# A change to a kernel

A Trainium2 kernel in raw Bass. Each change is traced through the code before it is run; then its result is given, and at the end why.

## The inputs

From the reference program:

~~~python
kernel_name = 'mk_adaln_attn_ffn_d1_seqx_r4_40bc87'
~~~

The reference program's inputs, by name, type and shape:

~~~text
x: float32 [64, 64, 1024]
cond_128: float32 [64, 128]
fside_S_0: float32 [64]
L0_cond_W0: float32 [128, 128]
L0_cond_b0: float32 [128]
L0_cond_W1: float32 [128, 128]
L0_cond_b1: float32 [128]
L0_cond_W2: float32 [128, 8]
L0_cond_b2: float32 [8]
L0_cond_weight: float32 [8, 64, 64, 1]
L0_cond_bias_k: float32 [8, 64]
L0_attn_Wq: float32 [1024, 32, 32]
L0_attn_bq: float32 [32, 32]
L0_attn_Wk: float32 [1024, 32, 1]
L0_attn_bk: float32 [32, 1]
L0_attn_Wv: float32 [1024, 32, 1]
L0_attn_bv: float32 [32, 1]
L0_cond2_weight: float32 [64, 16, 9]
L0_cond2_c_weight: float32 [64, 128]
L0_ffn_packed_weight: uint8 [512, 1024]
L0_ffn_scale: float32 []
L0_ffn_zero_point: float32 []
L0_ffn_bias: float32 [1024]
~~~

## The kernel

This version passes the check below.

~~~python
import concourse.bass as bass
from concourse import mybir
from contextlib import ExitStack
F32 = mybir.dt.float32
F32R = mybir.dt.float32r
I32 = mybir.dt.int32
U8 = mybir.dt.uint8
ALU = mybir.AluOpType
ACT = mybir.ActivationFunctionType
AX = mybir.AxisListType
P = 128
B, S, D = 64, 64, 1024
DH, NH = 32, 32
KE = 8
R = D // P
G, CG = 4, 16
TAPS, PAD = 9, 4
UB = 4
TU = 2
UT = UB * S
NU = B // UB
NT = NU * TU
SLOTS = 16
W3 = 3 * DH
COLS = 1 + G * UB * (P + 1)
HALF = D // 2
ZLIM = 1000.0
NX = 5
COLS_AT = {"cond": (0, B), "w0": (B, P), "w1": (B + P, P), "w2": (B + 2 * P, KE), "b0": (B + 2 * P + KE, 1),
           "b1": (B + 2 * P + KE + 1, 1), "cbias": (B + 2 * P + KE + 2, G), "part": (B + 2 * P + KE + 2 + G, 1)}
NCOLS = B + 2 * P + KE + 3 + G
ROW_AT = {"scale": 0, "zero": 1, "b2": 2, "bk": 2 + KE, "bv": 2 + KE + DH}
NROW = 2 + KE + 2 * DH
def block_program(nc, x, cols, row, mix_w, wq, bq, wkv, conv_w, ctx_w, packed_t, ffn_bias, out):
    ctx = ExitStack()
    with ctx:
        def sb(name, shape, dt=F32):
            return ctx.enter_context(nc.sbuf_tensor(name, shape, dt))
        def ps(name):
            return ctx.enter_context(nc.psum_tensor(name, [P, 512], F32))
        def sem(name):
            return ctx.enter_context(nc.semaphore(name))
        x_nat = sb("x_nat", [P, NX, TU, D])
        x_t = sb("x_t", [P, TU, R, P])
        x1_p = sb("x1_p", [P, TU, R, P])
        x_c = sb("x_c", [P, UB * G, P])
        w3 = sb("w3", [P, R, W3])
        z_sb = sb("z_sb", [P, TU, W3])
        qkv_bias = sb("qkv_bias", [P, TU, W3])
        qkv = sb("qkv", [P, TU, W3])
        prob = sb("prob", [P, TU, DH, DH])
        k_max = sb("k_max", [P, TU])
        k_min = sb("k_min", [P, TU])
        top = sb("top", [P, TU, DH])
        top2 = sb("top2", [P, TU, DH])
        den = sb("den", [P, TU, DH])
        rden = sb("rden", [P, TU, DH])
        num = sb("num", [P, TU, DH])
        o_sb = sb("o_sb", [P, TU, DH])
        c_in = sb("c_in", [P, 2, COLS], F32R)
        y_in = sb("y_in", [P, 2, COLS], F32R)
        c_hi, c_lo, y_hi, y_lo = c_in[:, 0, :], c_in[:, 1, :], y_in[:, 0, :], y_in[:, 1, :]
        u_sb = sb("u_sb", [P, 2, UB * P])
        u_hi = sb("u_hi", [P, 2, R, UT], F32R)
        u_lo = sb("u_lo", [P, 2, R, UT], F32R)
        w_ffn = sb("w_ffn", [P, R, D], F32R)
        cw_hi = sb("cw_hi", [P, 2, G, P], F32R)
        cw_lo = sb("cw_lo", [P, 2, G, P], F32R)
        mix_t = sb("mix_t", [P, NT, S])
        ffn_b = sb("ffn_b", [P, D])
        rest_hi = sb("rest_hi", [P, P], F32R)
        rest_lo = sb("rest_lo", [P, P], F32R)
        ident = sb("ident", [P, P])
        ones = sb("ones", [P, P])
        cols_sb = sb("cols_sb", [P, NCOLS])
        row_sb = sb("row_sb", [P, NROW])
        cond_sb, w0_sb, w1_sb, w2_sb, b0_sb, b1_sb, cbias_sb, part_sb = (
            cols_sb[:, at:at + n] for at, n in COLS_AT.values())
        sc = row_sb[:, 0:1]
        b2_sb = row_sb[0:B, ROW_AT["b2"]:ROW_AT["b2"] + KE]
        h_sb = sb("h_sb", [P, 2, B])
        att = sb("att", [B, 4, KE])
        att_s = sb("att_s", [B, 4])
        att_r = sb("att_r", [B, 3 * KE], F32R)
        att_t = sb("att_t", [3 * KE, B], F32R)
        mix_bias = sb("mix_bias", [P, NT])
        u_bias = sb("u_bias", [P, G, B])
        zp = sb("zp", [P, 5])
        zi = sb("zi", [P, 1], I32)
        flag = sb("flag", [1, 2], I32)
        bias3 = sb("bias3", [P, W3])
        col3 = sb("col3", [P, W3])
        cw = u_sb[:, :, :].rearrange("p y (g n) -> p y g n", g=G)
        def halves(t, rows):
            return t[rows, :, :, :].rearrange("p a b c -> p (a b c)")
        ew = slice(0, 3 * KE)
        mixw = halves(prob, ew), halves(x1_p, ew)
        mixw_hi = (u_hi[ew, 0, :, :].rearrange("k r t -> k (r t)"), u_hi[ew, 1, :, :].rearrange("k r t -> k (r t)"))
        mixw_r = (u_lo[ew, 0, :, :].rearrange("k r t -> k (r t)"), u_lo[ew, 1, :, :].rearrange("k r t -> k (r t)"))
        mixed = halves(prob, slice(0, B)), halves(x1_p, slice(0, B))
        packed = x_c[:, G:3 * G, :].rearrange("p n m -> p (n m)").bitcast(U8).rearrange("p (r n) -> p r n", n=HALF)
        low4 = x_nat[:, 4, 0, :].bitcast(U8).rearrange("p (r n) -> p r n", n=HALF)
        ctx_sb = x_c[:, 0:G, :]
        bq_tmp = ffn_b[:, :].rearrange("p (d h) -> p d h", h=NH)
        mixb_sb = qkv[0:2 * KE, :, :].rearrange("k t w -> k (t w)")[:, 0:P]
        p_z, p_sm, p_conv, p_ut = (ps(n) for n in ("p_z", "p_sm", "p_conv", "p_ut"))
        p_xt = [ps("p_xt0"), ps("p_xt1")]
        p_f = [ps("p_f0"), ps("p_f1")]
        p_mixed = [p_f[0], p_f[1], p_ut, p_z]
        mixed_dram = nc.dram_tensor("mixed_dram", [B, S * S], F32).ap()
        x1_dram = nc.dram_tensor("x1_dram", [B * S, R, P], F32).ap()
        s_small = sem("s_small")
        s_small2 = sem("s_small2")
        s_wq = [sem(f"s_wq{i}") for i in range(4)]
        s_wkv = sem("s_wkv")
        s_mw = [sem(f"s_mw{j}") for j in range(2)]
        s_pk = sem("s_pk")
        s_cw = sem("s_cw")
        s_x = [sem(f"s_xload{i}") for i in range(NX)]
        s_out = [sem(f"s_out{i}") for i in range(NX)]
        s_yd = [sem(f"s_yd{g}") for g in range(G)]
        s_pool0 = sem("s_pool0")
        s_pe0 = sem("s_pe0")
        s_act0 = sem("s_act0")
        s_mwh = sem("s_mwh")
        s_mwr = sem("s_mwr")
        s_att = sem("s_att")
        s_mixb = sem("s_mixb")
        s_zp = sem("s_zp")
        s_flag = sem("s_flag")
        s_rest = sem("s_rest")
        s_nib = sem("s_nib")
        s_col = sem("s_col")
        s_ub = sem("s_ub")
        s_mixed = sem("s_mixed")
        s_mixedc = sem("s_mixedc")
        s_mixedd = sem("s_mixedd")
        s_mixt = sem("s_mixt")
        s_bq = sem("s_bq")
        s_bqr = sem("s_bqr")
        s_ffb = sem("s_ffb")
        s_w3 = sem("s_w3")
        s_wf = sem("s_wf")
        s_xt = sem("s_xt")
        s_xtc = sem("s_xtc")
        s_z = sem("s_z")
        s_zc = sem("s_zc")
        s_mix = sem("s_mix")
        s_qb = sem("s_qb")
        s_qkv = sem("s_qkv")
        s_top = sem("s_top")
        s_score = sem("s_score")
        s_sub = sem("s_sub")
        s_exp = sem("s_exp")
        s_den = sem("s_den")
        s_pv = sem("s_pv")
        s_num = sem("s_num")
        s_rden = sem("s_rden")
        s_o = sem("s_o")
        s_x1 = sem("s_x1")
        s_x1p = sem("s_x1p")
        s_xb = sem("s_xb")
        s_x1s = [sem(f"s_x1s{t}") for t in range(TU)]
        s_xc = sem("s_xc")
        s_x2h = sem("s_x2h")
        s_x2l = sem("s_x2l")
        s_conv = sem("s_conv")
        s_u = sem("s_u")
        s_ut = sem("s_ut")
        s_uth = sem("s_uth")
        s_utl = sem("s_utl")
        s_f = sem("s_f")
        s_res = sem("s_res")
        block = ctx.enter_context(nc.Block())
        def xbuf(u):
            return x_nat[:, u % NX, :, :]
        def col(g, n):
            return 1 + (g * UB + n) * (P + 1)
        def runs(t, g):
            return t[:, col(g, 0):col(g, 0) + UB * (P + 1)].rearrange("p (n c) -> p n c", c=P + 1)[:, :, 0:P]
        def ut_view(t, u, g):
            v = t[:, u % 2, :, :].rearrange("p r (n c) -> p n r c", n=UB)
            return v[:, :, :, g * CG:(g + 1) * CG]
        N_SMALL, N_SMALL2 = 3, 1
        N_CW = 2 * R
        NI = NU + 4
        XT_SLOT = (0, 1, 2, 3)
        Z_SLOT = (4, 6)
        MIX_SLOT = (7, 8)
        TOP_SLOT = 8
        SCORE_SLOT = (9, 11)
        SUB_SLOT = (10, 12)
        EXP_SLOT = (11, 13)
        DEN_SLOT = (12, 14)
        PV_SLOT = (13, 15)
        NUM_SLOT = (15, 16)
        O_SLOT = (16, 17)
        X1_SLOT = (1, 2)
        X1P_SLOT = (3, 4)
        XC_SLOT = 5
        X2_SLOT = (10, 11, 13, 14)
        BIAS_SLOT = 4
        CONV_SLOT = (0, 3, 6, 9)
        UT_SLOT = (2, 5, 8, 11)
        FINISH_SLOT = (4, 8, 12)
        CONVERT_SLOT = (7, 15)
        AHEAD = 9
        XT_AHEAD = (9, 10, 12, 13)
        Z_AHEAD = (12, 14)
        EXP0_SLOT = (8, 11)
        X20_SLOT = (12, 13, 14, 15)
        CONV0_SLOT = (0, 1, 2, 3)
        UT0_SLOT = (2, 3, 4, 5)
        def conv_bank(c, g):
            return p_f[0] if c == 0 and g % 2 else p_conv
        def x2_slots(b):
            return X20_SLOT if b == 0 else X2_SLOT
        def stage_a(i, slot):
            if slot >= AHEAD:
                return (i + 1, XT_AHEAD, Z_AHEAD) if i < 2 else (i, (), ())
            return (i, (), ()) if i in (1, 2) or i >= NU else (i, XT_SLOT, Z_SLOT)
        def stage_c(c):
            return ((), ()) if not 0 <= c < NU else (CONV0_SLOT, UT0_SLOT) if c == 0 else (CONV_SLOT, UT_SLOT)
        @block.sync
        def _(eng):
            def load_x(u):
                if u >= NX:
                    eng.wait_ge(s_out[u % NX], 32 * (u // NX))
                for t in range(TU):
                    row = (u * TU + t) * P
                    eng.dma_start(x_nat[:, u % NX, t, :], x[row:row + P, :]).then_inc(s_x[u % NX], 16)
            def store(d, t):
                eng.wait_ge(s_res, 4 * d + 2 * t + 2)
                row = (d * TU + t) * P
                eng.dma_start(out[row:row + P, :], x_nat[:, d % NX, t, :]).then_inc(s_out[d % NX], 16)
            eng.dma_start(cols_sb[:, :], cols).then_inc(s_small, 16)
            eng.dma_start(row_sb[:, :], row.broadcast_to([P, NROW])).then_inc(s_small, 16)
            for j in range(2):
                eng.dma_start(mixw[j], mix_w[:, P + 2048 * j:P + 2048 * j + 2048]).then_inc(s_mw[j], 16)
            eng.dma_start(mixb_sb, mix_w[0:2 * KE, 0:P]).then_inc(s_small, 16)
            load_x(0)
            for c in range(4):
                eng.dma_start(x_nat[:, 1 + c, :, :], wq[:, 2 * c:2 * c + 2, :]).then_inc(s_wq[c], 16)
            for j, src in enumerate(mixed):
                eng.wait_ge(s_mixedc, 4 * (j + 1))
                eng.dma_start(mixed_dram[:, 2048 * j:2048 * j + 2048], src).then_inc(s_mixedd, 16)
            eng.wait_ge(s_mixedd, 32)
            for h in range(2):
                eng.dma_start(mix_t[h * S:h * S + S, :, :],
                              mixed_dram.rearrange("(t h) (i s) -> h i t s", h=2, i=S)[h]).then_inc(s_mixt, 16)
            for u in (1, 2):
                eng.wait_ge(s_w3, u)
                load_x(u)
            eng.wait_ge(s_bqr, 1)
            eng.dma_start(ffn_b[:, :], ffn_bias.broadcast_to([P, D])).then_inc(s_ffb, 16)
            for i in range(NI):
                a, b, d = i, i - 1, i - 3
                for slot in range(SLOTS):
                    if slot == 2 and 0 <= d - 1 < NU:
                        store(d - 1, 1)
                    if slot == 2 and a >= 1 and 3 <= a + 1 < NU:
                        if a + 1 < NX:
                            eng.wait_ge(s_w3, a + 1)
                        if a + 1 == NX - 1:
                            eng.wait_ge(s_wf, 1)
                        load_x(a + 1)
                    if 0 <= b < NU and slot in X1P_SLOT:
                        t = X1P_SLOT.index(slot)
                        eng.wait_ge(s_x1p, TU * b + t + 1)
                        at = (b * TU + t) * P
                        eng.dma_start(x1_dram[at:at + P], x1_p[:, t, :, :]).then_inc(s_x1s[t], 16)
                    if 0 <= b < NU and slot == XC_SLOT:
                        for t in range(TU):
                            eng.wait_ge(s_x1s[t], 16 * (b + 1))
                        if b == 0:
                            eng.wait_ge(s_ub, 1)
                            eng.wait_ge(s_wf, 2)
                        if b:
                            eng.wait_ge(s_x2l, G * b)
                        for r in range(R):
                            eng.dma_start(x_c[r * CG:(r + 1) * CG, :, :],
                                          x1_dram[b * UT:(b + 1) * UT, r, :].rearrange("(n c) m -> c n m", c=CG)).then_inc(s_xc, 16)
                    if 0 <= b < NU and slot in x2_slots(b):
                        g = x2_slots(b).index(slot)
                        eng.wait_ge(s_x2h, G * b + g + 1)
                        eng.wait_ge(s_x2l, G * b + g + 1)
                        if b:
                            eng.wait_ge(s_conv, G * (b - 1) + g + 1)
                        c0, n = col(g, 0), UB * (P + 1) - 1
                        src, dst = c_in[:, :, :].bitcast(F32), y_in[:, :, :].bitcast(F32)
                        eng.dma_start(dst[0:64, :, c0:c0 + n], src[0:64, :, c0 + 1:c0 + 1 + n]).then_inc(s_yd[g], 16)
                        eng.dma_start(dst[64:P, :, c0:c0 + n], src[64:P, :, c0 - 1:c0 - 1 + n]).then_inc(s_yd[g], 16)
                    if 0 <= d < NU and slot == 9:
                        store(d, 0)
            for k in range(NX):
                eng.wait_ge(s_out[k], 32 * len(range(k, NU, NX)))
        @block.gpsimd
        def _(eng):
            eng.memset(ident[:, :], 0.0).then_inc(s_pool0, 1)
            eng.memset(u_sb[:, :, :], 0.0).then_inc(s_pool0, 1)
            eng.memset(ones[:, :], 1.0).then_inc(s_pool0, 1)
            eng.wait_ge(s_pool0, 3)
            eng.affine_select(out=ident[:, :], in_=ident[:, :], compare_op=ALU.not_equal, fill=1.0,
                              base=0, pattern=[[-1, P]], channel_multiplier=1).then_inc(s_pool0, 1)
            for t in (c_in, y_in):
                eng.memset(t[:, :, 0:COLS:P + 1].bitcast(F32), 0.0).then_inc(s_pool0, 1)
            for r in range(R):
                lo, hi = max(0, r - PAD), min(R - 1, r + PAD)
                eng.dma_start(cw[r * CG:(r + 1) * CG, 0, :, lo * CG:(hi + 1) * CG],
                              conv_w[:, :, (lo - r + PAD) * CG:(hi - r + PAD + 1) * CG]).then_inc(s_cw, 16)
                lo, hi, k = (r + PAD, R - 1, 0) if r < PAD else (0, r - PAD, 12 - r)
                eng.dma_start(cw[r * CG:(r + 1) * CG, 1, :, lo * CG:(hi + 1) * CG],
                              conv_w[:, :, k * CG:(k + hi - lo + 1) * CG]).then_inc(s_cw, 16)
            eng.wait_ge(s_cw, 16 * N_CW)
            eng.tensor_copy(cw_hi[:, :, :, :], cw).then_inc(s_pool0, 1)
            eng.wait_ge(s_pool0, 7)
            eng.tensor_tensor(cw_lo[:, :, :, :], cw, cw_hi[:, :, :, :].bitcast(F32), ALU.subtract).then_inc(s_pool0, 1)
            for i in range(NI):
                b = i - 1
                for slot in range(SLOTS):
                    if 0 <= b < NU and slot in X1_SLOT:
                        t = X1_SLOT.index(slot)
                        eng.wait_ge(s_o, TU * b + t + 1)
                        xv = xbuf(b)[:, t, :].rearrange("p (d h) -> p d h", h=NH)
                        eng.tensor_tensor(xv, xv, o_sb[:, t, :].unsqueeze(2).broadcast_to([P, DH, NH]), ALU.add).then_inc(s_x1, 1)
                    if 0 <= b < NU and slot == BIAS_SLOT:
                        if b == 0:
                            eng.wait_ge(s_ffb, 16)
                        eng.wait_ge(s_x1p, TU * (b + 1))
                        eng.tensor_tensor(xbuf(b), xbuf(b), ffn_b[:, :].unsqueeze(1).broadcast_to([P, TU, D]), ALU.add).then_inc(s_xb, 1)
                    if 0 <= b < NU and slot in x2_slots(b):
                        g = x2_slots(b).index(slot)
                        eng.wait_ge(s_x2h, G * b + g + 1)
                        eng.tensor_tensor(runs(c_lo, g), x_c[:, g::G, :], runs(c_hi, g).bitcast(F32), ALU.subtract).then_inc(s_x2l, 1)
        @block.scalar
        def _(eng):
            for n, bias in enumerate((b0_sb, b1_sb)):
                eng.wait_ge(s_pe0, n + 1)
                eng.activation(h_sb[:, n, :], p_sm[:, 64 * n:64 * n + 64], ACT.Gelu, bias=bias).then_inc(s_act0, 1)
            eng.wait_ge(s_att, 3)
            eng.activation(att[:, 1, :], att[:, 0, :], ACT.Exp, accum_out=att_s[:, 2:3]).then_inc(s_act0, 1)
            eng.dma_start(w3[:, :, DH:W3], wkv).then_inc(s_wkv, 16)
            eng.dma_start(bq_tmp, bq.broadcast_to([P, DH * NH]).rearrange("p (d h) -> p d h", h=NH)).then_inc(s_bq, 16)
            eng.dma_start(ctx_sb, ctx_w).then_inc(s_small2, 16)
            eng.dma_start(packed, packed_t).then_inc(s_pk, 16)
            for c in range(8):
                eng.wait_ge(s_mixed, c + 1)
                eng.activation(mixed[c // 4][:, 512 * (c % 4):512 * (c % 4) + 512], p_mixed[c % 4][0:B, :], ACT.Copy).then_inc(s_mixedc, 1)
            def convert_weights(half):
                eng.wait_ge(s_nib, half + 1)
                eng.activation(w_ffn[:, :, half:D:2], (low4, packed)[half], ACT.Identity, bias=zp[:, 4:5]).then_inc(s_wf, 1)
            def xt_copy(a, k):
                eng.wait_ge(s_xt, 4 * a + k + 1)
                t, r0 = k // 2, 4 * (k % 2)
                if a and k % 2 == 0:
                    eng.wait_ge(s_z, TU * (a - 1) + t + 1)
                eng.activation(x_t[:, t, r0:r0 + 4, :], p_xt[k % 2][:, :].rearrange("p (r t) -> p r t", t=P), ACT.Copy).then_inc(s_xtc, 1)
            def z_copy(a, t):
                eng.wait_ge(s_z, TU * a + t + 1)
                if a:
                    eng.wait_ge(s_mix, TU * (a - 1) + t + 1)
                eng.activation(z_sb[:, t, :], p_z[:, 0:W3], ACT.Copy).then_inc(s_zc, 1)
            def x1_permute(b, t):
                eng.wait_ge(s_x1, TU * b + t + 1)
                if b:
                    eng.wait_ge(s_x1s[t], 16 * b)
                eng.activation(x1_p[:, t, :, :], xbuf(b)[:, t, :].rearrange("p (m r) -> p r m", r=R), ACT.Copy).then_inc(s_x1p, 1)
            def x2_hi(b, g):
                eng.wait_ge(s_xc, 16 * R * (b + 1))
                if b:
                    eng.wait_ge(s_conv, G * (b - 1) + g + 1)
                eng.activation(runs(c_hi, g), x_c[:, g::G, :], ACT.Copy).then_inc(s_x2h, 1)
            def ut_hi(c, g):
                eng.wait_ge(s_ut, G * c + g + 1)
                if c >= 2:
                    eng.wait_ge(s_f, 4 * (c - 1))
                eng.activation(ut_view(u_hi, c, g),
                               p_ut[:, :].rearrange("p (n r c) -> p n r c", n=UB, r=R), ACT.Copy).then_inc(s_uth, 1)
            def u_copy(c, g):
                eng.wait_ge(s_conv, G * c + g + 1)
                if c or g >= 2:
                    eng.wait_ge(s_ut, G * c + g - 1)
                elif g == 0:
                    eng.wait_ge(s_ub, 1)
                for n in range(UB):
                    ins = eng.activation(u_sb[:, g % 2, n * P:(n + 1) * P], conv_bank(c, g)[:, n * P:(n + 1) * P], ACT.Identity,
                                         bias=u_bias[:, g, UB * c + n:UB * c + n + 1], scale=sc)
                ins.then_inc(s_u, 1)
            for i in range(NI):
                a, b, c = i, i - 1, i - 2
                for slot in range(SLOTS):
                    (xa, xt_slots, z_slots), (conv_slots, ut_slots) = stage_a(i, slot), stage_c(c)
                    if slot in conv_slots:
                        u_copy(c, conv_slots.index(slot))
                    if slot in xt_slots:
                        xt_copy(xa, xt_slots.index(slot))
                    if slot in ut_slots:
                        ut_hi(c, ut_slots.index(slot))
                    if 0 <= b < NU and slot in x2_slots(b):
                        x2_hi(b, x2_slots(b).index(slot))
                    if 0 <= b < NU and slot in X1P_SLOT:
                        x1_permute(b, X1P_SLOT.index(slot))
                    if slot in z_slots:
                        z_copy(xa, z_slots.index(slot))
                    exp_slots = EXP_SLOT if a > 1 else EXP0_SLOT
                    if a < NU and slot in exp_slots:
                        t = exp_slots.index(slot)
                        eng.wait_ge(s_sub, TU * a + t + 1)
                        flat = prob[:, t, :, :].rearrange("p d e -> p (d e)")
                        eng.activation(flat, flat, ACT.Exp, scale=float(DH) ** -0.5).then_inc(s_exp, 1)
                    if i == 0 and slot in CONVERT_SLOT:
                        convert_weights(CONVERT_SLOT.index(slot))
        @block.vector
        def _(eng):
            def chunk_sum(c):
                eng.wait_ge(s_wq[c], 16)
                eng.tensor_reduce(w3[:, 2 * c:2 * c + 2, 0:DH],
                                  x_nat[:, 1 + c, :, :].rearrange("p t (d h) -> p t d h", h=NH), AX.X, ALU.add).then_inc(s_w3, 1)
            for j in range(2):
                eng.wait_ge(s_mw[j], 16)
                eng.tensor_copy(mixw_hi[j], mixw[j]).then_inc(s_mwh, 1)
            eng.wait_ge(s_small, 16 * N_SMALL)
            for j in range(2):
                eng.wait_ge(s_mwh, j + 1)
                eng.scalar_tensor_tensor(out=mixw_r[j], in0=mixw_hi[j].bitcast(F32), scalar=part_sb[ew, :], in1=mixw[j],
                                         op0=ALU.mult, op1=ALU.add).then_inc(s_mwr, 1)
            eng.wait_ge(s_pe0, 3)
            eng.tensor_tensor(att[:, 0, :], p_sm[0:B, 128:128 + KE], b2_sb, ALU.add).then_inc(s_att, 1)
            eng.wait_ge(s_att, 1)
            eng.tensor_reduce(att_s[:, 0:1], att[:, 0, :], AX.X, ALU.max).then_inc(s_att, 1)
            eng.wait_ge(s_att, 2)
            eng.tensor_scalar(att[:, 0, :], att[:, 0, :], att_s[:, 0:1], None, ALU.subtract).then_inc(s_att, 1)
            eng.wait_ge(s_act0, 3)
            eng.reciprocal(att_s[:, 3:4], att_s[:, 2:3]).then_inc(s_att, 1)
            eng.wait_ge(s_att, 4)
            eng.tensor_scalar(att[:, 2, :], att[:, 1, :], att_s[:, 3:4], None, ALU.mult).then_inc(s_att, 1)
            eng.wait_ge(s_att, 5)
            for n in (0, 2):
                eng.tensor_copy(att_r[:, n * KE:n * KE + KE], att[:, 2, :]).then_inc(s_att, 1)
            eng.wait_ge(s_att, 6)
            eng.tensor_tensor(att_r[:, KE:2 * KE], att[:, 2, :], att_r[:, 0:KE].bitcast(F32), ALU.subtract).then_inc(s_att, 1)
            eng.wait_ge(s_pe0, 4)
            eng.tensor_copy(att_t[:, :], p_sm[0:3 * KE, 192:192 + B]).then_inc(s_att, 1)
            eng.wait_ge(s_pe0, 5)
            for h in range(2):
                eng.tensor_copy(mix_bias[h * S:h * S + S, :], p_sm[h * S:h * S + S, 256 + h:256 + B:2]).then_inc(s_mixb, 1)
            zero = row_sb[:, ROW_AT["zero"]:ROW_AT["zero"] + 1]
            eng.tensor_scalar(zp[:, 1:2], zero, ZLIM, -ZLIM, ALU.min, ALU.max).then_inc(s_zp, 1)
            eng.wait_ge(s_zp, 1)
            eng.tensor_copy(zi[:, :], zp[:, 1:2]).then_inc(s_zp, 1)
            eng.wait_ge(s_zp, 2)
            eng.tensor_copy(zp[:, 2:3], zi[:, :]).then_inc(s_zp, 1)
            eng.wait_ge(s_zp, 3)
            eng.tensor_tensor(zp[:, 3:4], zp[:, 2:3], zero, ALU.subtract).then_inc(s_zp, 1)
            eng.tensor_scalar(zp[:, 4:5], zp[:, 2:3], -1.0, None, ALU.mult).then_inc(s_zp, 1)
            eng.wait_ge(s_zp, 4)
            rest = zp[:, 3:4].broadcast_to([P, P])
            eng.tensor_scalar(flag[0:1, 0:1], zp[0:1, 3:4], 0.0, None, ALU.not_equal).then_inc(s_flag, 1)
            eng.tensor_copy(rest_hi[:, :], rest).then_inc(s_rest, 1)
            eng.wait_ge(s_rest, 1)
            eng.tensor_tensor(rest_lo[:, :], rest, rest_hi[:, :].bitcast(F32), ALU.subtract).then_inc(s_rest, 1)
            for c in range(4):
                chunk_sum(c)
            eng.wait_ge(s_bq, 16)
            eng.tensor_reduce(bias3[:, 0:DH], bq_tmp, AX.X, ALU.add).then_inc(s_bqr, 1)
            eng.tensor_copy(bias3[:, DH:W3], row_sb[:, ROW_AT["bk"]:ROW_AT["bk"] + 2 * DH]).then_inc(s_bqr, 1)
            eng.wait_ge(s_pk, 16)
            eng.wait_ge(s_w3, 4)
            eng.tensor_scalar(low4, packed, 15, None, ALU.bitwise_and).then_inc(s_nib, 1)
            eng.wait_ge(s_nib, 1)
            eng.tensor_scalar(packed, packed, 4, None, ALU.logical_shift_right).then_inc(s_nib, 1)
            eng.wait_ge(s_pe0, 6)
            eng.tensor_copy(col3[:, :], p_sm[:, 320:320 + W3]).then_inc(s_col, 1)
            def bias_of_u():
                eng.wait_ge(s_pe0, 7)
                for g in range(G):
                    ins = eng.tensor_scalar(u_bias[:, g, :], p_conv[:, B * g:B * g + B], cbias_sb[:, g:g + 1], sc, ALU.add, ALU.mult)
                ins.then_inc(s_ub, 1)
            def softmax_top(a):
                q, k = qkv[:, :, 0:DH], qkv[:, :, DH:2 * DH]
                eng.wait_ge(s_qkv, a + 1)
                for dst, op in ((k_max, ALU.max), (k_min, ALU.min)):
                    eng.tensor_reduce(dst[:, :], k, AX.X, op).then_inc(s_top, 1)
                for n, (dst, src) in enumerate(((top, k_max), (top2, k_min))):
                    eng.wait_ge(s_top, 5 * a + n + 1)
                    eng.tensor_tensor(dst[:, :, :], q, src[:, :].unsqueeze(2).broadcast_to([P, TU, DH]), ALU.mult).then_inc(s_top, 1)
                eng.wait_ge(s_top, 5 * a + 4)
                eng.tensor_tensor(top[:, :, :], top[:, :, :], top2[:, :, :], ALU.max).then_inc(s_top, 1)
            def down(v):
                return v.unsqueeze(2).broadcast_to([P, DH, DH])
            def along(v):
                return v.unsqueeze(1).broadcast_to([P, DH, DH])
            def score(a, t):
                eng.tensor_tensor(prob[:, t, :, :], down(qkv[:, t, 0:DH]), along(qkv[:, t, DH:2 * DH]), ALU.mult).then_inc(s_score, 1)
            def subtract(a, t):
                eng.wait_ge(s_score, TU * a + t + 1)
                eng.wait_ge(s_top, 5 * a + 5)
                eng.tensor_tensor(prob[:, t, :, :], prob[:, t, :, :], down(top[:, t, :]), ALU.subtract).then_inc(s_sub, 1)
            def sum_exp(a, t):
                eng.wait_ge(s_exp, TU * a + t + 1)
                eng.tensor_reduce(den[:, t, :], prob[:, t, :, :], AX.X, ALU.add).then_inc(s_den, 1)
            def times_v(a, t):
                eng.wait_ge(s_den, TU * a + t + 1)
                eng.tensor_tensor(prob[:, t, :, :], prob[:, t, :, :], along(qkv[:, t, 2 * DH:]), ALU.mult).then_inc(s_pv, 1)
            def sum_v(b, t):
                eng.wait_ge(s_pv, TU * b + t + 1)
                eng.tensor_reduce(num[:, t, :], prob[:, t, :, :], AX.X, ALU.add).then_inc(s_num, 1)
            def divide(b, t):
                eng.wait_ge(s_den, TU * b + t + 1)
                eng.reciprocal(rden[:, t, :], den[:, t, :]).then_inc(s_rden, 1)
                eng.wait_ge(s_num, TU * b + t + 1)
                eng.wait_ge(s_rden, TU * b + t + 1)
                if b:
                    eng.wait_ge(s_x1, TU * (b - 1) + t + 1)
                eng.tensor_tensor(o_sb[:, t, :], num[:, t, :], rden[:, t, :], ALU.mult).then_inc(s_o, 1)
            def finish(d, f):
                t, j = f // 2, f % 2
                eng.wait_ge(s_f, 4 * d + f + 1)
                if f == 0:
                    eng.wait_ge(s_xb, d + 1)
                part = x_nat[:, d % NX, t, j * HALF:(j + 1) * HALF]
                eng.tensor_tensor(part, p_f[f % 2][:, :], part, ALU.add).then_inc(s_res, 1)
            for i in range(NI):
                a, b, c, d = i, i - 1, i - 2, i - 3
                for slot in range(SLOTS):
                    if slot == 0 and 0 <= d - 1 < NU:
                        finish(d - 1, 3)
                    if slot in FINISH_SLOT and 0 <= d < NU:
                        finish(d, FINISH_SLOT.index(slot))
                    ut_slots = stage_c(c)[1]
                    if slot in ut_slots:
                        g = ut_slots.index(slot)
                        eng.wait_ge(s_uth, G * c + g + 1)
                        eng.tensor_tensor(ut_view(u_lo, c, g), p_ut[:, :].rearrange("p (n r c) -> p n r c", n=UB, r=R),
                                          ut_view(u_hi, c, g).bitcast(F32), ALU.subtract).then_inc(s_utl, 1)
                    if a < NU and slot == TOP_SLOT:
                        if a == 0:
                            eng.wait_ge(s_col, 1)
                            eng.wait_ge(s_bqr, 2)
                        for t in range(TU):
                            eng.scalar_tensor_tensor(out=qkv_bias[:, t, :], in0=col3[:, :], scalar=mix_bias[:, TU * a + t:TU * a + t + 1],
                                                     in1=bias3[:, :], op0=ALU.mult, op1=ALU.add).then_inc(s_qb, 1)
                        eng.wait_ge(s_qb, TU * (a + 1))
                        eng.wait_ge(s_mix, TU * (a + 1))
                        eng.tensor_tensor(qkv[:, :, :], p_sm[:, 0:TU * W3].rearrange("p (t w) -> p t w", t=TU),
                                          qkv_bias[:, :, :], ALU.add).then_inc(s_qkv, 1)
                        softmax_top(a)
                    if a < NU:
                        for at, what in ((SCORE_SLOT, score), (SUB_SLOT, subtract), (DEN_SLOT, sum_exp), (PV_SLOT, times_v)):
                            if slot in at:
                                what(a, at.index(slot))
                    for u, at in ((a, slot), (b, slot + SLOTS)):
                        if 0 <= u < NU and at in NUM_SLOT:
                            sum_v(u, NUM_SLOT.index(at))
                        if 0 <= u < NU and at in O_SLOT:
                            divide(u, O_SLOT.index(at))
                    if i == 0 and slot == SLOTS - 1:
                        bias_of_u()
        @block.tensor
        def _(eng):
            mm = eng.matmul
            def transpose_x(a, k):
                if k == 0:
                    eng.wait_ge(s_x[a % NX], 32 * (a // NX + 1))
                if a or k >= 2:
                    eng.wait_ge(s_xtc, 4 * a + k - 1)
                t, r0 = k // 2, 4 * (k % 2)
                for r in range(4):
                    last = eng.transpose(p_xt[k % 2][:, r * P:(r + 1) * P], x_nat[:, a % NX, t, r0 + r:D:R], ident[:, :])
                last.then_inc(s_xt, 1)
            def project(a, t):
                if a == 0 and t == 0:
                    eng.wait_ge(s_w3, 4)
                    eng.wait_ge(s_wkv, 16)
                eng.wait_ge(s_xtc, 4 * a + 2 * t + 2)
                if a or t:
                    eng.wait_ge(s_zc, TU * a + t)
                else:
                    eng.wait_ge(s_mixedc, 8)
                for r in range(R):
                    last = mm(p_z[:, 0:W3], x_t[:, t, r, :], w3[:, r, :], start=(r == 0), stop=(r == R - 1))
                last.then_inc(s_z, 1)
            def mix(a, t):
                if t == 0:
                    if a == 0:
                        eng.wait_ge(s_mixt, 32)
                        eng.wait_ge(s_col, 1)
                    else:
                        eng.wait_ge(s_qkv, a)
                eng.wait_ge(s_zc, TU * a + t + 1)
                for h in range(2):
                    rows = slice(h * S, h * S + S)
                    last = mm(p_sm[rows, W3 * t:W3 * t + W3], mix_t[rows, TU * a + t, :], z_sb[rows, t, :], start=True, stop=True)
                last.then_inc(s_mix, 1)
            def conv(c, g):
                if c == 0 and g == 0:
                    eng.wait_ge(s_pool0, 8)
                before = G * c + g - (1 if c == 0 else 0)
                if before > 0:
                    eng.wait_ge(s_u, before)
                eng.wait_ge(s_x2l, G * c + g + 1)
                n = 0
                for k, (hi, lo) in enumerate(((c_hi, c_lo), (y_hi, y_lo))):
                    if k == 1:
                        eng.wait_ge(s_yd[g], 32 * (c + 1))
                    for w, src in ((cw_hi, hi), (cw_hi, lo), (cw_lo, hi)):
                        last = mm(conv_bank(c, g)[:, :], w[:, k, g, :], runs(src, g), start=(n == 0), stop=(n == 5))
                        n += 1
                last.then_inc(s_conv, 1)
            def transpose_u(c, g):
                eng.wait_ge(s_u, G * c + g + 1)
                if c or g:
                    eng.wait_ge(s_utl, G * c + g)
                for n in range(UB):
                    last = eng.transpose(p_ut[:, n * P:(n + 1) * P], u_sb[:, g % 2, n * P:(n + 1) * P], ident[:, :])
                last.then_inc(s_ut, 1)
            def linear(d, slot):
                f, q = slot // 4, slot % 4
                t, j = f // 2, f % 2
                if q == 0:
                    if f == 0:
                        if d == 0:
                            eng.wait_ge(s_wf, 2)
                        eng.wait_ge(s_utl, G * (d + 1))
                    if d or f >= 2:
                        eng.wait_ge(s_res, 4 * d + f - 1)
                if q == 3:
                    with eng.If(inexact != 0):
                        for r in range(R):
                            for u in (u_hi, u_lo):
                                for w in (rest_hi, rest_lo):
                                    mm(p_f[f % 2][:, :], u[:, d % 2, r, t * P:(t + 1) * P],
                                       w[:, :].unsqueeze(1).broadcast_to([P, HALF // P, P]), start=False, stop=False)
                for r in (2 * q, 2 * q + 1):
                    for u in (u_hi, u_lo):
                        last = mm(p_f[f % 2][:, :], u[:, d % 2, r, t * P:(t + 1) * P], w_ffn[:, r, j * HALF:(j + 1) * HALF],
                                  start=(r == 0 and u is u_hi), stop=(r == R - 1 and u is u_lo))
                if q == 3:
                    last.then_inc(s_f, 1)
            eng.wait_ge(s_small, 16 * N_SMALL)
            mm(p_sm[:, 0:B], w0_sb, cond_sb, start=True, stop=True).then_inc(s_pe0, 1)
            eng.wait_ge(s_act0, 1)
            mm(p_sm[:, B:2 * B], w1_sb, h_sb[:, 0, :], start=True, stop=True).then_inc(s_pe0, 1)
            eng.wait_ge(s_act0, 2)
            mm(p_sm[0:B, 128:128 + KE], h_sb[:, 1, :], w2_sb, start=True, stop=True).then_inc(s_pe0, 1)
            eng.wait_ge(s_att, 8)
            eng.wait_ge(s_pool0, 4)
            eng.transpose(p_sm[0:3 * KE, 192:192 + B], att_r[:, :].bitcast(F32), ident[0:B, 0:B]).then_inc(s_pe0, 1)
            eng.wait_ge(s_att, 9)
            mm(p_sm[:, 256:256 + B], mixb_sb, att_t[0:2 * KE, :].bitcast(F32), start=True, stop=True).then_inc(s_pe0, 1)
            for c in range(8):
                if c % 4 == 0:
                    eng.wait_ge(s_mwr, c // 4 + 1)
                if c >= 4:
                    eng.wait_ge(s_mixedc, c - 3)
                mm(p_mixed[c % 4][0:B, :], att_t[:, :], mixw_r[c // 4][:, 512 * (c % 4):512 * (c % 4) + 512],
                   start=True, stop=True).then_inc(s_mixed, 1)
            for k in range(4):
                transpose_x(0, k)
            for t in range(TU):
                project(0, t)
            eng.wait_ge(s_mixb, 2)
            for r in range(R):
                last = mm(p_sm[:, 320:320 + W3], ones[:, :], w3[:, r, :], start=(r == 0), stop=(r == R - 1))
            last.then_inc(s_pe0, 1)
            eng.wait_ge(s_small2, 16 * N_SMALL2)
            for g in range(G):
                last = mm(p_conv[:, B * g:B * g + B], ctx_sb[:, g, :], cond_sb, start=True, stop=True)
            last.then_inc(s_pe0, 1)
            eng.wait_ge(s_flag, 1)
            inexact = eng.value_load(flag[0:1, 0:1], min_val=0, max_val=1)
            for i in range(NI):
                a, c, d = i, i - 2, i - 3
                for slot in range(SLOTS):
                    if 0 <= d < NU:
                        linear(d, slot)
                    (xa, xt_slots, z_slots), (conv_slots, ut_slots) = stage_a(i, slot), stage_c(c)
                    if xa and slot in xt_slots:
                        transpose_x(xa, xt_slots.index(slot))
                    if slot in ut_slots:
                        transpose_u(c, ut_slots.index(slot))
                    if xa and slot in z_slots:
                        project(xa, z_slots.index(slot))
                    if slot in conv_slots:
                        conv(c, conv_slots.index(slot))
                    if a < NU and slot in MIX_SLOT:
                        mix(a, MIX_SLOT.index(slot))
def kernel(**inputs):
    import numpy as np
    from concourse import bacc
    from concourse.bass_utils import run_bass_kernel_spmd
    def arr(name):
        return np.asarray(inputs[name])
    conv_w = arr("L0_cond2_weight").reshape(G, CG, CG, TAPS).transpose(2, 0, 3, 1)[:, :, ::-1, :]
    ctx_w = arr("L0_cond2_c_weight").T.reshape(P, G, 1, CG)
    part = np.where(np.arange(P) < 2 * KE, 0, -1).astype(np.float32).reshape(P, 1)
    arrays = {
        "x": arr("x").reshape(B * S, D),
        "cols": np.concatenate([arr("cond_128").T, arr("L0_cond_W0"), arr("L0_cond_W1"), arr("L0_cond_W2"),
                                arr("L0_cond_b0").reshape(P, 1), arr("L0_cond_b1").reshape(P, 1),
                                np.tile(arr("fside_S_0").reshape(G, CG).T, (R, 1)), part], axis=1),
        "row": np.concatenate([arr("L0_ffn_scale").reshape(1), arr("L0_ffn_zero_point").reshape(1), arr("L0_cond_b2"),
                               arr("L0_attn_bk").reshape(DH), arr("L0_attn_bv").reshape(DH)]).reshape(1, NROW),
        "mix_w": np.tile(np.concatenate([arr("L0_cond_bias_k"), arr("L0_cond_bias_k"),
                                         arr("L0_cond_weight").reshape(KE, S, S).transpose(0, 2, 1).reshape(KE, S * S)], axis=1), (3, 1)),
        "wq": arr("L0_attn_Wq").reshape(P, R, DH * NH), "bq": arr("L0_attn_bq").reshape(1, DH * NH),
        "wkv": np.concatenate([arr("L0_attn_Wk").reshape(P, R, DH), arr("L0_attn_Wv").reshape(P, R, DH)], axis=2),
        "conv_w": conv_w.reshape(CG, G, TAPS * CG),
        "ctx_w": np.broadcast_to(ctx_w, (P, G, R, CG)).reshape(P, G, P),
        "packed_t": arr("L0_ffn_packed_weight").T.reshape(P, R, HALF),
        "ffn_bias": arr("L0_ffn_bias").reshape(1, D),
    }
    nc = bacc.Bacc("TRN2", target_bir_lowering=False, num_devices=1)
    args = {}
    for name, a in arrays.items():
        arrays[name] = a = np.ascontiguousarray(a)
        args[name] = nc.dram_tensor(name + "_in", a.shape, mybir.dt.from_np(a.dtype), kind="ExternalInput").ap()
    args["out"] = nc.dram_tensor("out_0", (B * S, D), F32, kind="ExternalOutput").ap()
    block_program(nc, **args)
    r = run_bass_kernel_spmd(nc, [{name + "_in": a for name, a in arrays.items()}], core_ids=[0])
    return r.results[0]["out_0"].reshape(B, S, D)
~~~

## The check

Each version is built for the chip and then run in the instruction-level simulator with its race detector on. The run must end, and the outputs must be finite and agree with the reference within bounds. A version can fail by a data race, a semaphore race, a deadlock, NaN or inf, wrong values, a read of memory that it has not written, or a refusal by the build. The simulator fills memory that was never written with NaN and refuses most reads of bytes that still belong to an earlier tile. The race detector takes semaphore waits and drains, with what follows from them, as order. Queue order serves between TensorE's matmuls and transposes, except in the row-tile case below; on another engine it does not order a compute instruction's write after an earlier compute instruction's read, whatever the distance. It also counts as data races, when nothing orders them, two engines on one PSUM bank and 32-partition quadrant, reads included; two matmuls from different row tiles of one tiling mode into one bank and quadrant; and two Pool instructions in which different Q7 cores both read or both write the same 16 partitions, the cores being counted from each operand's start partition. A wait on an engine's compute instruction covers its earlier compute instructions. Most reads of SBUF or PSUM bytes last written under another tensor's name are refused, padding included.

## Change 1, to the kernel above

~~~diff
--- before.py
+++ after.py
@@ -209,10 +209,21 @@
         Z_AHEAD = (12, 14)
         EXP0_SLOT = (8, 11)
         X20_SLOT = (12, 13, 14, 15)
-        CONV0_SLOT = (0, 1, 2, 3)
-        UT0_SLOT = (2, 3, 4, 5)
+        X1P1_SLOT = (0, 1)
+        XC1_SLOT = 2
+        MIX2_SLOT = (0, 1)
+        TOP2_SLOT = 2
+        SCORE2_SLOT = (2, 3)
+        SUB2_SLOT = (2, 3)
+        EXP2_SLOT = (3, 4)
+        CONV0_SLOT = (1, 2, 3, 4)
+        UT0_SLOT = (4, 5, 6, 7)
         def conv_bank(c, g):
             return p_f[0] if c == 0 and g % 2 else p_conv
+        def x1p_slots(b):
+            return X1P1_SLOT if b == 1 else X1P_SLOT
+        def mix_slots(a):
+            return MIX2_SLOT if a == 2 else MIX_SLOT
         def x2_slots(b):
             return X20_SLOT if b == 0 else X2_SLOT
         def stage_a(i, slot):
@@ -264,12 +275,12 @@
                         if a + 1 == NX - 1:
                             eng.wait_ge(s_wf, 1)
                         load_x(a + 1)
-                    if 0 <= b < NU and slot in X1P_SLOT:
-                        t = X1P_SLOT.index(slot)
+                    if 0 <= b < NU and slot in x1p_slots(b):
+                        t = x1p_slots(b).index(slot)
                         eng.wait_ge(s_x1p, TU * b + t + 1)
                         at = (b * TU + t) * P
                         eng.dma_start(x1_dram[at:at + P], x1_p[:, t, :, :]).then_inc(s_x1s[t], 16)
-                    if 0 <= b < NU and slot == XC_SLOT:
+                    if 0 <= b < NU and slot == (XC1_SLOT if b == 1 else XC_SLOT):
                         for t in range(TU):
                             eng.wait_ge(s_x1s[t], 16 * (b + 1))
                         if b == 0:
@@ -398,11 +409,11 @@
                         ut_hi(c, ut_slots.index(slot))
                     if 0 <= b < NU and slot in x2_slots(b):
                         x2_hi(b, x2_slots(b).index(slot))
-                    if 0 <= b < NU and slot in X1P_SLOT:
-                        x1_permute(b, X1P_SLOT.index(slot))
+                    if 0 <= b < NU and slot in x1p_slots(b):
+                        x1_permute(b, x1p_slots(b).index(slot))
                     if slot in z_slots:
                         z_copy(xa, z_slots.index(slot))
-                    exp_slots = EXP_SLOT if a > 1 else EXP0_SLOT
+                    exp_slots = EXP_SLOT if a > 2 else EXP2_SLOT if a == 2 else EXP0_SLOT
                     if a < NU and slot in exp_slots:
                         t = exp_slots.index(slot)
                         eng.wait_ge(s_sub, TU * a + t + 1)
@@ -533,7 +544,7 @@
                         eng.wait_ge(s_uth, G * c + g + 1)
                         eng.tensor_tensor(ut_view(u_lo, c, g), p_ut[:, :].rearrange("p (n r c) -> p n r c", n=UB, r=R),
                                           ut_view(u_hi, c, g).bitcast(F32), ALU.subtract).then_inc(s_utl, 1)
-                    if a < NU and slot == TOP_SLOT:
+                    if a < NU and slot == (TOP2_SLOT if a == 2 else TOP_SLOT):
                         if a == 0:
                             eng.wait_ge(s_col, 1)
                             eng.wait_ge(s_bqr, 2)
@@ -546,7 +557,8 @@
                                           qkv_bias[:, :, :], ALU.add).then_inc(s_qkv, 1)
                         softmax_top(a)
                     if a < NU:
-                        for at, what in ((SCORE_SLOT, score), (SUB_SLOT, subtract), (DEN_SLOT, sum_exp), (PV_SLOT, times_v)):
+                        for at, what in ((SCORE2_SLOT if a == 2 else SCORE_SLOT, score), (SUB2_SLOT if a == 2 else SUB_SLOT, subtract),
+                                         (DEN_SLOT, sum_exp), (PV_SLOT, times_v)):
                             if slot in at:
                                 what(a, at.index(slot))
                     for u, at in ((a, slot), (b, slot + SLOTS)):
@@ -683,8 +695,8 @@
                         project(xa, z_slots.index(slot))
                     if slot in conv_slots:
                         conv(c, conv_slots.index(slot))
-                    if a < NU and slot in MIX_SLOT:
-                        mix(a, MIX_SLOT.index(slot))
+                    if a < NU and slot in mix_slots(a):
+                        mix(a, mix_slots(a).index(slot))
 def kernel(**inputs):
     import numpy as np
     from concourse import bacc
~~~

### Trace

1. The diff, hunk by hunk.
 - Slot constants: adds X1P1 (0,1), XC1 2, MIX2 (0,1), TOP2 2, SCORE2 and SUB2 (2,3), EXP2 (3,4). CONV0 goes from (0,1,2,3) to (1,2,3,4), and UT0 from (2,3,4,5) to (4,5,6,7). Adds `x1p_slots` and `mix_slots`.
 - Sync: the store of x1_p to x1_dram (s_x1s) and the load of x_c (s_xc) for b = 1 move to slots 0, 1 and 2.
 - Scalar: `x1_permute` for b = 1 moves to slots 0, 1 (s_x1p); exp for a = 2 moves to slots 3, 4 (prob, s_exp).
 - Vector: the top stage for a = 2 moves to slot 2 (qkv_bias, qkv, p_sm); score and subtract move to slots 2, 3 (prob).
 - Tensor: mix for a = 2 moves to slots 0, 1 (p_sm, s_mix). Through CONV0/UT0, conv and transpose_u for c = 0 also shift, with their scalar and vector partners. All of this falls in i = 2, where a = 2, b = 1, c = 0, d = -1.

2. Does early mix(2,t) have its inputs? It waits `s_qkv, a` = 2, met in i = 1 slot 8, and `s_zc` = 5 and 6. z_copy(2,t) comes from `stage_a(1, slot)` with Z_AHEAD (12, 14), so it is already issued in i = 1. The p_sm write follows the vector read of unit 1 through s_qkv = 2. The two row halves write output rows 0-63 and 64-127, so they use different quadrants. This move holds.

3. Does the vector order of i = 2 hold? Slot 0: sum_v(1,1) (NUM_SLOT 16), divide(1,0). Slot 1: divide(1,1), which waits s_num = 4. Slot 2: top stage, score(2,0), subtract(2,0). Score writes prob over what sum_v(1,t) read; the waits on s_num at 3 and 4 have passed by then. qkv was last read by times_v(1,1), which the s_pv = 4 wait in sum_v covers. qkv_bias was read by the qkv add, which `s_qkv, a + 1` covered. Top was read by the subtracts, and s_sub → s_exp → sum_exp covers that. No race appears here.

4. Does x1_permute(1,t) in slots 0, 1 wait on something behind it? It waits s_x1 = 3 and 4. Pool does those adds in slots 1, 2 after s_o = 3 and 4, from divide(1,t) in vector slots 0, 1. Pool has nothing else in slots 0-2 of i = 2, and vector does not need scalar before its slot 2. The s_x1s = 16 wait is met from b = 0. So both permutes complete.

5. Sync slot 2: `load_x(3)`, then x_c for b = 1 after s_x1s = 32 on both and `s_x2l, G * b` = 4, which pool reached in i = 1. Those pool subtracts each waited s_x2h, so the scalar reads of x_c are covered too. This closes.

6. Now the conv group of c = 0. The tensor queue in i = 2, with order inside a slot transpose_u, project, conv, mix:
 - slot 0: mix(2,0)
 - slot 1: conv(0,0), mix(2,1)
 - slot 2: conv(0,1)
 - slot 3: conv(0,2), which waits s_u = 1
 - slot 4: transpose_u(0,0), waits s_u = 1; conv(0,3), waits s_u = 2
 - slot 5: transpose_u(0,1), waits s_u = 2 and `s_utl, G * c + g` = 1
 - slots 6, 7: transpose_u(0,2), (0,3).
 conv(0,0) writes p_conv, which bias_of_u read; sync waited s_ub before x_c of b = 0, and s_xc → s_x2h → s_x2l carries it. Not a race.

7. The scalar queue in i = 2, with order inside a slot u_copy, xt_copy, ut_hi, x2_hi, permute, z_copy, exp:
 - slot 0: permute(1,0)
 - slot 1: u_copy(0,0), waits s_conv = 1; permute(1,1)
 - slot 2: u_copy(0,1), waits s_conv = 2
 - slot 3: u_copy(0,2), waits s_conv = 3 and s_ut = 1; exp(2,0), waits s_sub = 5
 - slot 4: u_copy(0,3), then ut_hi(0,0), then exp(2,1)
 - slot 5: ut_hi(0,1).
 Through slot 3 this progresses: s_u = 1 frees conv(0,2) and then transpose_u(0,0), so s_ut = 1 arrives. That transpose needs no s_utl, since `if c or g` is false. u_copy(0,2) passes and raises s_u to 3. exp(2,0) passes, as vector reaches subtract(2,0) without scalar.

8. Slot 4 on scalar: can u_copy(0,3) pass? Its line is `if c or g >= 2: eng.wait_ge(s_ut, G * c + g - 1)`, giving s_ut ≥ 2. s_conv = 4 arrives, as conv(0,3) needs only s_u = 2. s_ut = 2 needs transpose_u(0,1), which needs s_utl ≥ 1. The only producer of s_utl = 1 is the vector subtract of g = 0, in its slot 4, which does `eng.wait_ge(s_uth, G * c + g + 1)` = 1. The only producer of s_uth = 1 is ut_hi(0,0), issued on scalar in slot 4. In the loop body `if slot in conv_slots: u_copy(...)` stands above `if slot in ut_slots: ut_hi(...)`, so ut_hi(0,0) is behind u_copy(0,3). The cycle is: scalar u_copy(0,3) → s_ut 2 → transpose_u(0,1) → s_utl 1 → vector g = 0 → s_uth 1 → scalar ut_hi(0,0), queued behind the start.

9. Might the indices be off by one? In (1,2,3,4), slot 4 gives g = 3; in (4,5,6,7), slot 4 gives g = 0. With the former (0,1,2,3) and (2,3,4,5), ut_hi(0,0) was in slot 2 and u_copy(0,3) in slot 3, so s_uth = 1 came first. The regular tables put u_copy(c,3) in slot 9 and ut_hi(c,0) in slot 2, also open. The new tables leave a gap of three slots between conv g and its transpose, and u_sb has only two halves (`g % 2`), which is what the s_ut wait protects. s_ut, s_utl and s_uth have no other increments in the printed code. The Trainium skill states ScalarE's queue as strict FIFO, so ut_hi(0,0) cannot pass a blocked u_copy(0,3).

10. Remaining places. The pool bias add for b = 1 in slot 4 waits s_x1p = 4, after both permutes. num of unit 1, read by divide, is ordered before sum_v(2,t) by s_o → s_x1 → permute, ahead of exp on scalar, then s_exp. No race was found before the stall.

11. Weighing: the early mix, softmax and permute moves hold. The shift of CONV0/UT0 closes a cycle in i = 2, slot 4, that does not depend on timing. The forecast is that scalar, tensor and vector stop for ever there: a deadlock.

Verdict before the run: it deadlocks (chance of passing: 2 in 100).

### Result

The version deadlocked.

~~~text
DeadlockException: Deadlock detected!
simulate(): machine quiescent with 45 timeline(s) still parked — deadlock:
  core 0 I-1123: parked on SemWait { wait: SyncWait { sync_type: semaphore, id: 173, ant_name: Some("s_ut"), wait_mode: sem_ge_imm, wait_value: Some(2), wait_reg: None }, receive_overhead_ns: 8 }
  core 0 I-130: parked on SemWait { wait: SyncWait { sync_type: semaphore, id: 169, ant_name: Some("s_x2h"), wait_mode: sem_ge_imm, wait_value: Some(5), wait_reg: None }, receive_overhead_ns: 0 }
  core 0 I-2379: parked on SemWait { wait: SyncWait { sync_type: semaphore, id: 174, ant_name: Some("s_uth"), wait_mode: sem_ge_imm, wait_value: Some(1), wait_reg: None }, receive_overhead_ns: 7 }
[cut]
~~~

## Trying a fix

Step 8 found this fault. I-1123, parked on s_ut at 2, is u_copy(0,3); I-2379, parked on s_uth at 1, is the vector subtract of g = 0. I-130, on s_x2h at 5, is Sync waiting downstream.

~~~diff
--- before.py
+++ after.py
@@ -218,5 +218,5 @@
         EXP2_SLOT = (3, 4)
         CONV0_SLOT = (1, 2, 3, 4)
-        UT0_SLOT = (4, 5, 6, 7)
+        UT0_SLOT = (3, 4, 5, 6)
         def conv_bank(c, g):
             return p_f[0] if c == 0 and g % 2 else p_conv
~~~

With ut_hi(0,0) in slot 3, s_uth = 1 precedes u_copy(0,3); s_utl = 1 then frees transpose_u(0,1), and s_ut reaches 2. The two tables keep their former distance of two slots. The new meeting is slot 3: ut_hi(0,0) stands before exp(2,0), whose s_sub = 5 comes from vector slot 2, so no cycle closes. All counts stay. A race among the early moves, hidden by the stall, remains the smaller risk. Chance of passing: 93 in 100.

The patched version passed the check.

The pass confirms that the wait cycle is gone and that no race in the early moves shows in this check; the patched version was not run on a chip. The patch cures the fault and adds no wait. It gives up one slot of the shift of `UT0_SLOT`, and keeps the rest of the change. Placing `ut_hi` above `u_copy` in the scalar loop body is another place to mend, untried. No hunk was tested alone.

## Why change 1 failed

A wait cannot be met when every path to its increment runs through an instruction queued behind the waiter. The Trainium skill states ScalarE's queue as strict FIFO, and the code's waits supply the rest. Before the change, `ut_hi(0,0)` in slot 2 stood ahead of `u_copy(0,3)` in slot 3. A chip would hang too: the waits cannot be met on any timing (not run).

The trace in hindsight. Step 8 decided it, and step 9 confirmed the indices and the queue rule. The first result settles that the run stalls in slot 4 of i = 2 as traced; it left the part of step 10 on sum_v(2,t) untested. The patched version keeps the early mix, softmax and permute moves, and its pass agrees with steps 2 to 5 and 10. No second fault showed.

To carry over. When slot tables are shifted so that the stages that read a ring buffer start later against the stages that fill it, write out each engine's order over the slots of both tables, and inside any slot that they share, and follow the ring's wait back through every engine to see whether its source is queued behind the waiter.
